# Gather-tile pools and job scheduling of the two sparse graph layers: one pool for neighbour rows, a separate tag for residual rows, and a slot budget in the work loop

A Trainium2 kernel in Tile, reviewed for correctness before it was run.

## The reference

~~~python
import numpy as np
import jax
import jax.numpy as jnp
def _softmax(x, axis=-1):
    return jax.nn.softmax(x, axis=axis)
def _gelu(x):
    return jax.nn.gelu(x, approximate=True)
def _silu(x):
    return jax.nn.silu(x)
def _sigmoid(x):
    return jax.nn.sigmoid(x)
def _layernorm(x, axis=-1, eps=1e-5):
    m = jnp.mean(x, axis=axis, keepdims=True)
    v = jnp.var(x, axis=axis, keepdims=True)
    return (x - m) / jnp.sqrt(v + eps)
def _scatter_add(tgt, idx, src, axis=0):
    return tgt.at[idx].add(src)
def _segment_sum(src, seg, n):
    return jax.ops.segment_sum(src, seg, n)
kernel_name = 'mk_adj_resnorm_d2_adj_1024_f61994'
def setup_inputs(seed: int = 0):
    np.random.seed(seed)
    _w = jnp.asarray
    def _rec_inputs():
        import jax
        import jax.numpy as jnp
        _gk = jax.random.key(seed)
        x = -0.0002928 + 1 * jax.random.normal(jax.random.fold_in(_gk, 1), (2708, 1024), jnp.float32)
        _w = (1.0 + jnp.arange(2708, dtype=jnp.float32)) ** -0.5
        _w = _w / _w.mean()
        _pij = jnp.clip(0.0014771 * _w[:, None] * _w[None, :], 0.0, 1.0)
        _a = jax.random.uniform(jax.random.fold_in(_gk, 2), (2708, 2708)) < _pij
        _af = _a.astype(jnp.float32)
        adj = _af
        return x, adj
    x, adj = _rec_inputs()
    def _L0_gnn_setup():
        import jax, jax.numpy as jnp
        import numpy as np
        import math
        SENT_DIM = 1024
        N_SENT = 4096
        key = jax.random.key(seed)
        ks = jax.random.split(key, 8)
        D = SENT_DIM
        s = 1.0 / math.sqrt(D)
        return {'sent_embed': jax.random.normal(ks[0], (N_SENT, D), dtype=jnp.float32), 'adj_tensor': jax.random.randint(ks[1], (N_SENT, N_SENT), 0, 2).astype(jnp.float32), 'W_q': jax.random.uniform(ks[2], (D, D), jnp.float32, -s, s), 'b_q': jax.random.uniform(ks[3], (D,), jnp.float32, -s, s), 'W_k': jax.random.uniform(ks[4], (D, D), jnp.float32, -s, s), 'b_k': jax.random.uniform(ks[5], (D,), jnp.float32, -s, s), 'W_v': jax.random.uniform(ks[6], (D, D), jnp.float32, -s, s), 'b_v': jax.random.uniform(ks[7], (D,), jnp.float32, -s, s)}
    _L0_gnn_all = _L0_gnn_setup()
    _L0_gnn_in = {k: v for k, v in _L0_gnn_all.items() if k in ('W_q', 'b_q', 'W_k', 'b_k', 'W_v', 'b_v', )}
    del _L0_gnn_all
    def _L1_gnn_setup():
        import jax, jax.numpy as jnp
        import numpy as np
        N = 8192
        IN_FEATURES = 1024
        OUT_FEATURES = 1024
        key = jax.random.key(seed)
        k_x, k_adj, k_w, k_b = jax.random.split(key, 4)
        x = jax.random.normal(k_x, (N, IN_FEATURES), dtype=jnp.float32)
        adj = jax.random.uniform(k_adj, (N, N), dtype=jnp.float32)
        stdv = 1.0 / np.sqrt(OUT_FEATURES)
        weight = jax.random.uniform(k_w, (IN_FEATURES, OUT_FEATURES), dtype=jnp.float32, minval=-stdv, maxval=stdv)
        bias = jax.random.uniform(k_b, (OUT_FEATURES,), dtype=jnp.float32, minval=-stdv, maxval=stdv)
        return {'x': x, 'adj': adj, 'weight': weight, 'bias': bias}
    _L1_gnn_all = _L1_gnn_setup()
    _L1_gnn_in = {k: v for k, v in _L1_gnn_all.items() if k in ('weight', 'bias', )}
    del _L1_gnn_all
    return {
        "x": x,
        "adj": adj,
        "L0_gnn_W_q": _L0_gnn_in["W_q"],
        "L0_gnn_b_q": _L0_gnn_in["b_q"],
        "L0_gnn_W_k": _L0_gnn_in["W_k"],
        "L0_gnn_b_k": _L0_gnn_in["b_k"],
        "L0_gnn_W_v": _L0_gnn_in["W_v"],
        "L0_gnn_b_v": _L0_gnn_in["b_v"],
        "L1_gnn_weight": _L1_gnn_in["weight"],
        "L1_gnn_bias": _L1_gnn_in["bias"],
    }
def reference(x, adj, L0_gnn_W_q, L0_gnn_b_q, L0_gnn_W_k, L0_gnn_b_k, L0_gnn_W_v, L0_gnn_b_v, L1_gnn_weight, L1_gnn_bias):
    import jax
    import jax.numpy as jnp
    def _L0_gnn_ref(sent_embed, adj_tensor, W_q, b_q, W_k, b_k, W_v, b_v):
        import jax, jax.numpy as jnp
        import numpy as np
        import math
        SENT_DIM = 1024
        N_SENT = 4096
        q = sent_embed @ W_q.T + b_q
        k = sent_embed @ W_k.T + b_k
        v = sent_embed @ W_v.T + b_v
        scale = 1.0 / math.sqrt(sent_embed.shape[-1])
        z = scale * (q @ k.T)
        spare_z = z * adj_tensor
        spare_z = jnp.where(spare_z == 0.0, jnp.asarray(-10000.0, spare_z.dtype), spare_z)
        attn = jax.nn.softmax(spare_z, axis=1)
        out = attn @ v
        return jax.nn.relu(out)
    def _L1_gnn_ref(x, adj, weight, bias):
        import jax, jax.numpy as jnp
        import numpy as np
        N = 8192
        IN_FEATURES = 1024
        OUT_FEATURES = 1024
        support = jnp.matmul(x, weight)
        output = jnp.matmul(adj, support)
        return output + bias
    x = _layernorm(x + _L0_gnn_ref(x, adj, L0_gnn_W_q, L0_gnn_b_q, L0_gnn_W_k, L0_gnn_b_k, L0_gnn_W_v, L0_gnn_b_v), axis=-1)
    x = _layernorm(x + _L1_gnn_ref(x, adj, L1_gnn_weight, L1_gnn_bias), axis=-1)
    return x
~~~

## The kernel before

This version deadlocked:

~~~text
DeadlockException: Deadlock detected!
Tile bias1_4701 (needed by I-4702, InstDMACopy from kernel.py::779) is waiting for a slot of tag 'bias' of pool 'hub' (bufs=1); all of that tag's slots are held by bias_bc_1486.
Tile g_2679 (needed by I-2682, InstDMACopy from kernel.py::384) is waiting for a slot of tag 'g' (without tag= or offset=, a tile's tag is its name) of pool 'g2' (bufs=3); all of that tag's slots are held by g_2554, g_2625, g_2671.
If the tiles on a line above must be live at the same time, raise bufs= for their tag or give some of them another tag.
  line 1097, in kernel: with _tile.TileContext(nc) as tc:
~~~

Parts that the change does not touch are left out, as marked.

~~~python
import math
from contextlib import ExitStack
import concourse.bass as bass
import concourse.tile as tile
from concourse import mybir
from concourse._compat import with_exitstack
from concourse.masks import make_identity
F32 = mybir.dt.float32
BF16 = mybir.dt.bfloat16
I32 = mybir.dt.int32
U16 = mybir.dt.uint16
U8 = mybir.dt.uint8
AF = mybir.ActivationFunctionType
ALU = mybir.AluOpType
AX = mybir.AxisListType
PSUM = bass.MemoryType.PSUM
DRAM = bass.MemoryType.DRAM
P = 128
EPS = 1e-5
MASKED = -10000.0
HALF = 512
HUB = 32
SLOTS = [23, 11, 8, 7, 6, 5, 5, 4, 4, 4, 3, 3, 3, 3, 2, 2, 2, 2, 1, 1, 1, 0]
PIECE = 6
KEYS = 24
RANGES = 6
CLASSES = list(range(1, 14)) + [15, 17, 20, 24]
EARLY = 12
SORT = 7
G1, G2 = 10, 3
REC = 28
ROW, DEG = 24, 25
# ... lines 33 to 54 left out
def sparse_part(ctx, tc, x, xT, adj, wqT, wkT, wvT, bq, bk, bv, w1, b1, out):
    nc = tc.nc
    N, D = x.shape
    DC = D // P
    NH = D // HALF
    scale = 1.0 / math.sqrt(D)
    NB = (N + P - 1) // P
    assert NB == len(SLOTS)
    rows = [min(P, N - b * P) for b in range(NB)]
    NBP = NB * P
    G = P // HUB
    GW = N // G
    assert GW * G == N
    HC = -(-GW // P)
# ... lines 69 to 71 left out
    HT = -(-GW * G // D)
    cut = [GW * t // HT for t in range(HT + 1)]
    hub_parts = [(cut[t], cut[t + 1] - cut[t]) for t in range(HT)]
    YW = D + 4
    last = [b for b in range(NB) if SLOTS[b] == 0]
    single = [b for b in range(NB) if SLOTS[b] == 1]
    dram = ctx.enter_context(tc.tile_pool(name="scratch", bufs=1, space=DRAM))
    y_d = dram.tile([N, YW], F32, name="y_d")
    x1_d = dram.tile([N, D], F32, name="x1_d")
    tab_d = dram.tile([NBP, REC], I32, name="tab_d")
    flags = ctx.enter_context(tc.tile_pool(name="flags", bufs=1))
    flag = flags.tile([1, 1], I32, name="flag")
    es = ExitStack()
    with es, tc.manual_schedule():
        const = es.enter_context(tc.tile_pool(name="const", bufs=1))
        stat = es.enter_context(tc.tile_pool(name="stat", bufs=4))
        wm_pool = tc.alloc_tile_pool(name="wm", bufs=1, side="right", reuse_waits="tile")
        wv_pool = tc.alloc_tile_pool(name="wv", bufs=1, side="right", reuse_waits="tile")
        wk_pool = tc.alloc_tile_pool(name="wk", bufs=1, side="right")
        p_o = es.enter_context(tc.tile_pool(name="p_o", bufs=4, space=PSUM))
        p_tr = es.enter_context(tc.tile_pool(name="p_tr", bufs=2, space=PSUM))
        p_mm = es.enter_context(tc.tile_pool(name="p_mm", bufs=2, space=PSUM))
        lists = tc.alloc_tile_pool(name="lists", bufs=1)
        la = tc.alloc_tile_pool(name="la", bufs=3)
        wb = tc.alloc_tile_pool(name="wb", bufs=1)
        def load_rows(dst, src, r0, n, queue=nc.sync):
            m = n // 16 * 16
            queue.dma_start(out=dst[:m], in_=src[r0:r0 + m])
            if m < n:
                queue.dma_start(out=dst[m:n], in_=src[r0 + m:r0 + n])
        bq_sb = const.tile([P, DC], F32, name="bq_sb")
        bk_sb = const.tile([P, DC], F32, name="bk_sb")
        nc.sync.dma_start(out=bq_sb, in_=bq)
        nc.sync.dma_start(out=bk_sb, in_=bk)
        wq_i = wm_pool.tile([P, DC, D], F32, name="wq_i", tag="m")
        wk_i = wk_pool.tile([P, DC, D], F32, name="wk_i")
# ... lines 108 to 111 left out
        ident = const.tile([P, P], F32, name="ident")
        make_identity(nc, ident)
        ones = const.tile([P, P], F32, name="ones")
        nc.vector.memset(ones, 1.0)
        negh = const.tile([P, 1], F32, name="negh")
        nc.vector.memset(negh, -0.5)
        xb_bc = const.tile([P, D], F32, name="xb_bc")
        xbT = const.tile([P, DC], F32, name="xbT")
        tabs = const.tile([P, NB, REC], I32, name="tabs")
        degs = const.tile([P, NB], F32, name="degs")
        valid = const.tile([P, NB, ROW], F32, name="valid")
        nms = const.tile([P, NB], F32, name="nms")
        nc.vector.memset(nms, 0.0)
        hub_row = const.tile([P, 1], I32, name="hub_row")
        hub_i = const.tile([P, 1], I32, name="hub_i")
        u_col = const.tile([P, DC], F32, name="u_col")
        y_col = const.tile([P, DC], F32, name="y_col")
        bqk = const.tile([P, 1], F32, name="bqk")
        beta = const.tile([P, 1], F32, name="beta")
        iota = lists.tile([P, N], U16, name="iota")
        nc.gpsimd.iota(iota, pattern=[[1, N]], base=1, channel_multiplier=0,
                       allow_small_or_imprecise_dtypes=True)
        own_i = lists.tile([P, NB], I32, name="own_i")
        nc.gpsimd.iota(own_i, pattern=[[P, NB]], base=0, channel_multiplier=1)
        own = lists.tile([P, NB], F32, name="own")
        lower = lists.tile([P, P], F32, name="lower")
# ... lines 138 to 140 left out
        same = const.tile([P, HUB], F32, name="same")
# ... lines 142 to 144 left out
        alike = const.tile([P, P], F32, name="alike")
        for g in range(G):
            nc.vector.tensor_copy(alike[:, g * HUB:(g + 1) * HUB], same)
        def bcast_rows(dst, col):
            for g in range(DC // 4):
                tr = p_tr.tile([P, 4, P], F32, name="tr")
# ... lines 151 to 154 left out
        junk = lists.tile([P, N], U8, name="junk")
        cnt = lists.tile([P, NB], F32, name="cnt")
        neg = lists.tile([P, NB], F32, name="neg")
        keys = lists.tile([P, NB, KEYS], F32, name="keys")
# ... lines 159 to 163 left out
        def load_adj():
            b = len(loaded)
            if b < NB:
                a = la.tile([P, N], F32, name="a")
# ... lines 168 to 170 left out
        def list_columns():
# ... lines 172 to 177 left out
            few = lists.tile([P, 8 * (len(cuts) - 1)], F32, name="few", bufs=2)
# ... lines 179 to 185 left out
        b_bc = la.tile([P, N], F32, name="a")
# ... lines 187 to 189 left out
        wq_o = wv_pool.tile([P, DC, D], F32, name="wq_o", tag="v")
        wk_o = wb.tile([P, DC, D], F32, name="wk_o")
        def flip_w(dst, src):
            n = 0
            for c in range(DC):
                for g in range(DC // 4):
                    tr = p_tr.tile([P, 4, P], F32, name="tr")
# ... lines 197 to 218 left out
        xa = tc.alloc_tile_pool(name="xa", bufs=2, side="right", reuse_waits="tile")
        xs = xa.tile([P, DC, NB], F32, name="xs", bufs=1)
        junka = xa.tile([P, P], F32, name="junka", bufs=1)
        junkc = xa.tile([P, D], U8, name="junkc", bufs=1)
        xts = []
        def load_x():
# ... lines 225 to 228 left out
            xt = xa.tile([P, DC, P], F32, name="xt")
# ... lines 230 to 236 left out
        m_sb = wm_pool.tile([P, DC, D], F32, name="m_sb", tag="m")
        done = 0
        for i in range(DC):
            for h in range(NH):
                hs = slice(h * HALF, (h + 1) * HALF)
                po = p_o.tile([P, HALF], F32, name="po")
# ... lines 243 to 249 left out
        y_bc = xa.tile([P, D], F32, name="y_bc", bufs=1)
        u_bc = xa.tile([P, D], F32, name="u_bc", bufs=1)
        bcast_rows(y_bc, y_col)
        bcast_rows(u_bc, u_col)
        mm = p_mm.tile([P, HALF], F32, name="mm")
# ... lines 255 to 257 left out
        def load_xn():
            b = len(xns)
            if b < NB:
                xn = xa.tile([P, D], F32, name="xn", bufs=1)
# ... lines 262 to 264 left out
        def y_block(b):
# ... lines 266 to 272 left out
            yo = xa.tile([P, YW], F32, name="yo")
            nc.gpsimd.memset(yo[:, D:YW], 0.0)
            for h in range(NH):
                hs = slice(h * HALF, (h + 1) * HALF)
                po = p_o.tile([P, HALF], F32, name="po")
# ... lines 278 to 294 left out
        NK = len(CLASSES) + 2
        NKB = NK * NB
        deg = lists.tile([P, NB], F32, name="deg")
        hot = lists.tile([P, NK, NB], F32, name="hot")
        hot_f = hot.rearrange("p k b -> p (k b)")
        def sort_begin():
            got = lists.tile([P, NB, KEYS], F32, name="got")
            nc.vector.tensor_scalar(got, keys, 0.0, None, op0=ALU.is_gt)
            capn = lists.tile([P, NB], F32, name="capn")
            nc.vector.tensor_reduce(capn, got, AX.X, ALU.add)
            nc.vector.tensor_tensor(capn, capn, cnt, op=ALU.not_equal)
            nc.vector.scalar_tensor_tensor(capn, neg, 0.0, capn, op0=ALU.is_gt, op1=ALU.max)
            nc.vector.scalar_tensor_tensor(deg, capn, 10000.0, cnt, op0=ALU.mult, op1=ALU.add)
            past = lists.tile([P, NB], F32, name="past")
            nc.vector.tensor_scalar(past, own, float(N), float(NK - 2), op0=ALU.is_ge, op1=ALU.add)
            kk = lists.tile([P, NB], F32, name="kk")
            nc.vector.memset(kk, 0.0)
            for least in CLASSES:
                nc.vector.scalar_tensor_tensor(kk, deg, float(least), kk, op0=ALU.is_ge, op1=ALU.add)
            nc.vector.tensor_sub(kk, past, kk)
            for k in range(NK):
                nc.vector.tensor_scalar(hot[:, k, :], kk, float(k), None, op0=ALU.is_equal)
        def sort_end():
            before = p_mm.tile([P, HALF], F32, name="mm")
            nc.tensor.matmul(before[:, :NKB], lower, hot_f, start=True, stop=True)
            total = p_mm.tile([P, HALF], F32, name="mm")
            nc.tensor.matmul(total[:, :NKB], ones, hot_f, start=True, stop=True)
            one_row = lists.tile([P, NKB], F32, name="one_row")
            nc.vector.memset(one_row, 1.0)
            upto = lists.tile([P, NKB], F32, name="upto")
# ... lines 325 to 328 left out
            pos = lists.tile([P, NB], F32, name="pos")
            nc.vector.tensor_reduce(pos, upto.rearrange("p (k b) -> p b k", b=NB), AX.X, ALU.add)
            pos_i = lists.tile([P, NB], I32, name="pos_i")
            nc.vector.tensor_copy(pos_i, pos)
            rec = lists.tile([P, NB, REC], I32, name="rec")
            nc.vector.memset(rec[:, :, ROW:], 0)
            own1 = lists.tile([P, NB], F32, name="own1")
            nc.vector.tensor_scalar_add(own1, own, 1.0)
            fill = lists.tile([P, NB, ROW], F32, name="fill")
            nc.vector.scalar_tensor_tensor(fill, keys, 0.0, own1.unsqueeze(2).to_broadcast([P, NB, ROW]),
                                           op0=ALU.is_equal, op1=ALU.mult)
            nc.vector.scalar_tensor_tensor(rec[:, :, 0:ROW], keys, -1.0, fill, op0=ALU.add, op1=ALU.add)
            nc.vector.tensor_copy(rec[:, :, ROW], own)
            nc.vector.tensor_copy(rec[:, :, DEG], deg)
            spacer = lists.tile([P, 1], F32, name="spacer")
            for b in range(NB):
                nc.gpsimd.memset(spacer, 0.0)
                put = nc.gpsimd.indirect_dma_start(
                    out=tab_d[:, :], out_offset=bass.IndirectOffsetOnAxis(ap=pos_i[:, b:b + 1], axis=0),
                    in_=rec[:, b, :], in_offset=None)
                tc.declare_no_dep(put.ins, group="tab", reason="disjoint rows: positions are unique")
                tc.add_to_no_dep_group("tab", put.ins)
            nc.sync.dma_start(out=tabs, in_=tab_d.rearrange("(b p) e -> p b e", p=P))
            for g in range(G):
                nc.sync.dma_start(out=hub_row[g * HUB:(g + 1) * HUB], in_=tab_d[0:HUB, ROW:ROW + 1])
            for g in range(G):
                gs = slice(g * HUB, (g + 1) * HUB)
                nc.vector.tensor_scalar(hub_i[gs], hub_row[gs], float(G), float(g), op0=ALU.mult, op1=ALU.add)
            nc.vector.tensor_copy(degs, tabs[:, :, DEG])
            for j in range(ROW):
                nc.vector.tensor_scalar(valid[:, :, j], degs, float(j), None, op0=ALU.is_gt)
        for b in range(SORT):
# ... lines 361 to 370 left out
        hp = es.enter_context(tc.tile_pool(name="hub", bufs=1, reuse_waits="tile"))
        wp = es.enter_context(tc.tile_pool(name="work", bufs=2, reuse_waits="tile"))
        g1 = es.enter_context(tc.tile_pool(name="g1", bufs=G1, reuse_waits="tile"))
        gps = [g1]
        late = []
        turn_g = [0]
        bias_bc = hp.tile([P, D], F32, name="bias_bc", tag="bias")
        junkv = hp.tile([P, D], U8, name="junkv")
        junks = hp.tile([P, D], U8, name="junks")
        def g_tile(shape=None):
            turn_g[0] += 1
            return gps[turn_g[0] % len(gps)].tile([P, D] if shape is None else shape, F32, name="g", tag="g")
        def gather_at(src, at, n, dst):
            nc.gpsimd.indirect_dma_start(out=dst[:n], out_offset=None, in_=src,
                                         in_offset=bass.IndirectOffsetOnAxis(ap=at, axis=0))
            return dst
        def gather(src, b, word, n):
            return gather_at(src, tabs[:n, b, word:word + 1], n, g_tile())
        def gather_y(b):
            yg = late[0].tile([P, YW], F32, name="yg", bufs=2)
            return gather_at(y_d[:, :], tabs[:rows[b], b, ROW:ROW + 1], rows[b], yg)
        def scatter(dst, b, n, src, group):
            put = nc.gpsimd.indirect_dma_start(
                out=dst, out_offset=bass.IndirectOffsetOnAxis(ap=tabs[:n, b, ROW:ROW + 1], axis=0),
                in_=src[:n], in_offset=None)
            tc.declare_no_dep(put.ins, group=group, reason="disjoint rows: a row's number is in one record")
            tc.add_to_no_dep_group(group, put.ins)
        def flip(r, part=None):
            rT = wp.tile([P, DC, P], F32, name="rT")
            if part is not None:
                tr = p_tr.tile([P, 4, P], F32, name="tr")
# ... lines 402 to 404 left out
                nc.scalar.copy(rT[:, :, :HUB], hub)
            lo = 0 if part is None else HUB
            for g in range(DC // 4):
                tr = p_tr.tile([P, 4, P], F32, name="tr")
# ... lines 409 to 411 left out
                nc.scalar.copy(rT[:, g * 4:g * 4 + 4, lo:], tr[:, :, lo:])
            return rT
        def norm_begin(t, sm, n):
            nm = stat.tile([P, 1], F32, name="lnm")
            nc.vector.tensor_scalar_mul(nm[:n], sm[:n], -1.0 / D)
            vs = stat.tile([P, 1], F32, name="vs")
            nc.scalar.activation(junks[:n], t[:n], AF.Square, bias=nm[:n], accum_out=vs[:n])
            return nm, vs
        def norm_end(t, nm, vs, n):
            ve = stat.tile([P, 1], F32, name="ve")
            nc.vector.tensor_scalar(ve[:n], vs[:n], 1.0 / D, EPS, op0=ALU.mult, op1=ALU.add)
            rstd = stat.tile([P, 1], F32, name="rstd")
            nc.gpsimd.tensor_tensor(rstd[:n], ve[:n], negh[:n], ALU.pow)
            nmr = stat.tile([P, 1], F32, name="nmr")
# ... lines 426 to 430 left out
        def attend(b, got):
            J, n = SLOTS[b], rows[b]
            parts = -(-J // PIECE)
            cut = [J * i // parts for i in range(parts + 1)]
            yg = gather_y(b)
            for i in range(parts):
                j0, m = cut[i], cut[i + 1] - cut[i]
                xg = [gather(x, b, j0 + j, n) for j in range(m)]
                yield
                s = stat.tile([P, PIECE], F32, name="s")
                for j in range(m):
                    score(yg, xg[j], s[:n, j:j + 1], n)
                z = stat.tile([P, PIECE], F32, name="z")
                nc.vector.scalar_tensor_tensor(z[:n, :m], s[:n, :m], yg[:n, D:D + 1], valid[:n, b, j0:j0 + m],
                                               op0=ALU.add, op1=ALU.mult)
                e = stat.tile([P, PIECE], F32, name="e")
                nc.vector.tensor_scalar(e[:n, :m], z[:n, :m], 0.0, MASKED, op0=ALU.is_equal, op1=ALU.mult)
                nc.vector.tensor_add(z[:n, :m], z[:n, :m], e[:n, :m])
                nm = nms[:n, b:b + 1] if parts == 1 else stat.tile([P, 1], F32, name="nm", bufs=6)[:n]
                nc.vector.tensor_reduce(nm, z[:n, :m], AX.X, ALU.max, negate=True)
                if i:
                    both = nms[:n, b:b + 1] if i == parts - 1 else stat.tile([P, 1], F32, name="nm", bufs=6)[:n]
                    nc.vector.tensor_tensor(both, nm, nm_past, op=ALU.min)
                    nm = both
                    turn = stat.tile([P, 1], F32, name="turn")
                    nc.scalar.activation(turn[:n], nm_past, AF.Exp, bias=nm, scale=-1.0)
                den = stat.tile([P, 1], F32, name="den")
                pr = stat.tile([P, PIECE], F32, name="pr")
# ... lines 459 to 462 left out
                if i == parts - 1:
                    rden = stat.tile([P, 1], F32, name="rden")
# ... lines 465 to 470 left out
                else:
                    r = wp.tile([P, D], F32, name="r", bufs=4)
# ... lines 473 to 480 left out
        def attend_one(b):
            n = rows[b]
            xg = gather(x, b, 0, n)
            rest = stat.tile([P, 1], F32, name="rest")
            nc.vector.tensor_scalar(rest[:n], valid[:n, b, 0:1], -1.0, 1.0, op0=ALU.mult, op1=ALU.add)
            r = wp.tile([P, D], F32, name="r", bufs=4)
# ... lines 487 to 489 left out
        def check_one(b):
# ... lines 491 to 494 left out
            s = stat.tile([P, 1], F32, name="s1")
            score(yg, xg, s[:n], n)
            nc.vector.tensor_add(s[:n], s[:n], yg[:n, D:D + 1])
            e = stat.tile([P, 1], F32, name="e1")
# ... lines 499 to 503 left out
        def finish0(b, po, xr):
            n = rows[b]
            t = late[0].tile([P, D], F32, name="t", bufs=3)
# ... lines 507 to 510 left out
            sm = stat.tile([P, 1], F32, name="sm")
# ... lines 512 to 518 left out
        a0 = hp.tile([P, GW], F32, name="a0")
        aT = hp.tile([P, HC, P], F32, name="aT")
        pT = hp.tile([P, HC, P], F32, name="pT")
        y0T = hp.tile([P, DC, HUB], F32, name="y0T")
        part = hp.tile([P, D], F32, name="part")
        gather_at(adj.rearrange("n (g k) -> (n g) k", g=G), hub_i, P, a0)
        x0 = gather_at(x, hub_row, P, g_tile())
        def hub_flip(dst, src):
            for k0 in range(0, HC, 4):
                tr = p_tr.tile([P, 4, P], F32, name="tr")
# ... lines 529 to 535 left out
        def hub_x():
            x0T = g_tile([P, DC, HUB])
            for g in range(DC // 4):
                tr = p_tr.tile([P, 4, P], F32, name="tr")
# ... lines 540 to 543 left out
            cc0 = stat.tile([P, 1], F32, name="cc0", bufs=1)
# ... lines 545 to 548 left out
        def hub_y(x0T):
            tr = p_tr.tile([P, 4, P], F32, name="tr")
# ... lines 551 to 567 left out
        def hub_scores(k):
            while k and hub_steps and len(sc_done) < len(hub_steps):
                t, d = hub_steps[len(sc_done)]
                k0, nk = hub_parts[t]
                if d == 0:
                    sc.append(p_mm.tile([P, HALF], F32, name="mm"))
# ... lines 574 to 576 left out
                if d == DC - 1:
                    nc.vector.scalar_tensor_tensor(a0[:, k0:k0 + nk], sc[t][:, :nk], cc0, a0[:, k0:k0 + nk],
                                                   op0=ALU.add, op1=ALU.mult)
                sc_done.append(1)
                k -= 1
        sc_done = []
        def hub_softmax():
# ... lines 584 to 586 left out
            top = stat.tile([P, 1], F32, name="top", bufs=1)
            nc.vector.tensor_reduce(top, a0, AX.X, ALU.max)
            tr = p_tr.tile([P, 4, P], F32, name="tr")
            nc.tensor.transpose(tr[:, 0, :], top.to_broadcast([P, P]), ident)
            tops = stat.tile([P, HUB], F32, name="tops", bufs=1)
            nc.vector.tensor_reduce(tops, tr[:, 0, :].rearrange("p (g r) -> p r g", g=G), AX.X, ALU.max)
            nm0 = stat.tile([P, 1], F32, name="nm0", bufs=1)
            nc.vector.scalar_tensor_tensor(junkv[:, :HUB], tops, -1.0, same, op0=ALU.mult, op1=ALU.mult, accum_out=nm0)
            den = stat.tile([P, 1], F32, name="den0", bufs=1)
            nc.scalar.activation(a0, a0, AF.Exp, bias=nm0, accum_out=den)
            return den
        def hub_weights(den):
            mm = p_mm.tile([P, HALF], F32, name="mm")
            nc.tensor.matmul(mm[:, :1], alike, den, start=True, stop=True)
            rden = stat.tile([P, 1], F32, name="rden0", bufs=1)
            nc.vector.reciprocal(rden, mm[:, :1])
            nc.vector.tensor_scalar(a0, a0, rden, None, op0=ALU.mult)
        def hub_rows(lT, src):
            acc = [p_mm.tile([P, HALF], F32, name="mm") for _ in range(NH)]
            for k, (c0, n) in enumerate(hub_chunks):
                xc = []
                for g in range(G):
                    xc.append(g_tile())
                    load_rows(xc[g], src, g * GW + c0, n)
                yield
                for h in range(NH):
# ... lines 613 to 618 left out
            yield
        got = {}
        wv_sb = wv_pool.tile([P, DC, D], F32, name="wv_sb", tag="v")
        load_xm(G1 - 1)
        for b in range(SORT + 1, NB):
            y_block(b)
            i = b - SORT
            if i == 1:
                nc.sync.dma_start(out=wv_sb, in_=wvT.rearrange("(c p) n -> p c n", p=P))
                nc.sync.dma_start(out=bias_bc, in_=bv.to_broadcast([P, D]))
            if i == 4:
# ... lines 630 to 632 left out
            if 6 <= i <= 8:
                hub_scores(G1 - 1)
                load_xm(G1 - 1)
            if i == 9:
                den0 = hub_softmax()
# ... lines 638 to 647 left out
        for b in single[::-1]:
            got[b] = attend_one(b)
        late.append(tc.alloc_tile_pool(name="late", bufs=1, side="right", reuse_waits="tile"))
        gps.append(tc.alloc_tile_pool(name="g2", bufs=G2, side="right", reuse_waits="tile"))
        w1_sb = wm_pool.tile([P, DC, D], F32, name="w1_sb", tag="m")
        class Work:
            def __init__(self, jobs, make, cost):
                self.jobs, self.make, self.cost = list(jobs), make, cost
                self.running, self.issued = {}, []
            def issue(self):
                if self.jobs and not (self.issued and self.issued[-1] == self.jobs[0]):
                    b = self.jobs.pop(0)
                    if b not in self.running:
                        self.running[b] = self.make(b)
                    next(self.running[b])
                    self.issued.append(b)
            def take(self):
                if not self.issued:
                    self.issue()
                return self.issued.pop(0)
            def run(self, fillers, want):
                fillers = list(fillers)
                past = None
                while (self.jobs or self.issued) and want():
                    if past is not None and self.head() == past:
                        next(self.running[past])
                        past = None
                    b = self.take()
                    self.issue()
                    gen = self.running[b]
                    next(gen)
                    if past is not None:
                        next(self.running[past])
                    elif fillers:
                        next(fillers.pop(0))
                    next(gen)
                    past = b
                    want.spent(self.cost(b))
                while fillers:
                    next(fillers.pop(0))
                if past is not None:
                    next(self.running[past])
            def head(self):
                return self.issued[0] if self.issued else self.jobs[0] if self.jobs else None
        STEP = 14.7
        class Plan:
            def __init__(self, got):
                self.got, self.credit, self.need, self.turned = got, 0.0, None, set()
            def __call__(self):
                if self.need is not None and self.need not in self.got:
                    return True
                return self.credit > 0 and len([c for c in self.got if c not in self.turned]) < 3
            def spent(self, us):
                self.credit -= us
        def stage(order, work, got, turn, w, residual, end, end_cost, hooks):
            plan = Plan(got)
            for b in order[:2]:
                plan.need = b
                work.run([], plan)
            turned = {order[0]: turn(order[0])}
            plan.turned.add(order[0])
            ends = []
            for i, b in enumerate(order):
                xr = residual(b)
                if i + 1 < len(order):
                    turned[order[i + 1]] = turn(order[i + 1])
                    plan.turned.add(order[i + 1])
                po = []
                rT = turned.pop(b)
                if rT is not None:
                    for h in range(NH):
                        acc = p_o.tile([P, HALF], F32, name="po")
                        for c in range(DC):
                            nc.tensor.matmul(acc, rT[:, c, :], w[:, c, h * HALF:(h + 1) * HALF],
                                             start=(c == 0), stop=(c == DC - 1))
                        po.append(acc)
                    plan.credit += STEP - end_cost
                for hook in hooks.get(i, ()):
                    hook()
                if i > 1:
                    next(ends[i - 2])
                plan.need = order[i + 2] if i + 2 < len(order) else None
                work.run([ends[i - 1]] * 2 if i else [], plan)
                if i > 1:
                    next(ends[i - 2])
                ends.append(end(b, po, xr))
            plan.credit = 1e9
            plan.turned = set(order)
            next(ends[-2])
            work.run([ends[-1]] * 2, plan)
            next(ends[-2])
            next(ends[-1])
            next(ends[-1])
        def turn0(b):
            if b in last:
                rT = wp.tile([P, DC, P], F32, name="rT")
                nc.vector.tensor_copy(rT, xbT.unsqueeze(2).to_broadcast([P, DC, P]))
                return rT
            return flip(got[b], part if b == 0 else None)
        for b in last:
            got[b] = None
        order = last + single[::-1] + [17, 16, 15, 0, 14, 1, 13, 2, 12, 3, 11, 4, 10, 5, 9, 6, 8, 7]
        one = [("one", b) for b in single[::-1]]
        jobs = [17, 0, 16, 0, 15, 0, one[0], 0, 14, 1, one[1], 1, 13, 2, one[2], 2, 12, 3, 11, 3, 10, 4, 5, 9, 6, 8, 7]
        order = last + single[::-1] + [17, 16, 15, 0, 14, 1, 13, 2, 12, 3, 11, 10, 4, 5, 9, 6, 8, 7]
        def cost0(b):
            return 2.0 if isinstance(b, tuple) else 1.5 + 2.6 * SLOTS[b] / -(-SLOTS[b] // PIECE)
        def load_w1():
            nc.sync.dma_start(out=w1_sb, in_=w1.rearrange("(c p) n -> p c n", p=P))
        stage(order, Work(jobs, lambda b: check_one(b[1]) if isinstance(b, tuple) else attend(b, got), cost0), got,
              turn0, wv_sb, lambda b: gather(x, b, ROW, rows[b]), finish0, 3.3, {4: [load_w1]})
        def cover():
            cap = stat.tile([P, NB], F32, name="cap", bufs=1)
            for b in range(NB):
                nc.vector.memset(cap[:, b:b + 1], float(SLOTS[b]))
            nc.vector.memset(cap[:HUB, 0:1], 1e9)
            nc.vector.memset(nms[:HUB, 0:1], 0.0)
            if rows[-1] < P:
                nc.vector.memset(cap[:, NB - 1:NB], 1e9)
                nc.vector.memset(cap[:rows[-1], NB - 1:NB], float(SLOTS[-1]))
            over = stat.tile([P, NB], F32, name="over", bufs=1)
            nc.vector.tensor_tensor(over, degs, cap, op=ALU.is_gt)
            low = stat.tile([P, NB], F32, name="low", bufs=1)
            nc.vector.tensor_scalar(low, nms, 9000.0, None, op0=ALU.is_gt)
            nc.vector.tensor_add(over, over, low)
            some = stat.tile([P, 1], F32, name="some", bufs=1)
            nc.vector.tensor_reduce(some, over, AX.X, ALU.max)
            mm = p_tr.tile([P, 4, P], F32, name="tr")
            nc.tensor.matmul(mm[:, 0, :1], ones, some, start=True, stop=True)
            nc.vector.tensor_scalar(flag, mm[:1, 0, :1], 0.0, None, op0=ALU.is_gt)
        bias1 = hp.tile([P, D], F32, name="bias1", tag="bias")
        nc.sync.dma_start(out=bias1, in_=b1.to_broadcast([P, D]))
        got1 = {}
        def sum_rows(b):
            J, n = SLOTS[b], rows[b]
            parts = -(-J // PIECE)
            cut = [J * i // parts for i in range(parts + 1)]
            for i in range(parts):
                xg = [gather(x1_d[:, :], b, j, n) for j in range(cut[i], cut[i + 1])]
                yield
                for j in range(cut[i], cut[i + 1]):
                    if j == 0:
                        r = wp.tile([P, D], F32, name="r", bufs=4)
                        nc.vector.tensor_scalar(r[:n], xg[0][:n], valid[:n, b, 0:1], None, op0=ALU.mult)
                    else:
                        nc.vector.scalar_tensor_tensor(r[:n], xg[j - cut[i]][:n], valid[:n, b, j:j + 1], r[:n],
                                                       op0=ALU.mult, op1=ALU.add)
# ... lines 795 to 798 left out
        def finish1(b, po, xr):
            n = rows[b]
            t = late[0].tile([P, D], F32, name="t", bufs=3)
            for h in range(len(po)):
                hs = slice(h * HALF, (h + 1) * HALF)
                nc.vector.tensor_add(t[:n, hs], po[h][:n], bias1[:n, hs])
            yield
            sm = stat.tile([P, 1], F32, name="sm")
            nc.vector.scalar_tensor_tensor(t[:n], t[:n] if po else bias1[:n], 1.0, xr[:n], op0=ALU.mult, op1=ALU.add,
                                           accum_out=sm[:n])
            nm, vs = norm_begin(t, sm, n)
# ... lines 810 to 814 left out
        for b in last:
            got1[b] = None
        order = single[::-1] + last + [17, 16, 15, 0, 14, 1, 13, 2, 12, 3, 11, 4, 10, 5, 9, 6, 8, 7]
        jobs = single[::-1] + [17, 0, 16, 0, 15, 0, 14, 0, 1, 13, 1, 2, 12, 2, 3, 11, 3, 4, 10, 5, 9, 6, 8, 7]
        av1 = hub_rows(aT, x1_d)
        def step_av1():
            next(av1, None)
        stage(order, Work(jobs, sum_rows, lambda b: 0.3 + 1.4 * SLOTS[b] / -(-SLOTS[b] // PIECE)), got1,
              lambda b: None if b in last else flip(got1[b], part if b == 0 else None), w1_sb,
              lambda b: gather(x1_d[:, :], b, ROW, rows[b]), finish1, 3.3,
              {0: [step_av1], 1: [step_av1], 2: [step_av1], 3: [step_av1], 4: [step_av1], 5: [step_av1, step_av1],
               9: [cover]})
        for pool in (gps[1], late[0], wv_pool, wm_pool):
            pool.release()
    return flag
def dense_part(tc, x, xT, adj, adjT, wqT, wkT, wvT, bq, bk, bv, w1, b1, out):
    with ExitStack() as ctx:
        dense_body(ctx, tc, x, xT, adj, adjT, wqT, wkT, wvT, bq, bk, bv, w1, b1, out)
def dense_body(ctx, tc, x, xT, adj, adjT, wqT, wkT, wvT, bq, bk, bv, w1, b1, out):
    nc = tc.nc
    N, D = x.shape
    DC = D // P
    HALF = 512
    NH = D // HALF
# ... lines 839 to 841 left out
    if rest:
        if rest <= 64:
            rest += sizes.pop()
            first = (rest // 2 + 15) // 16 * 16
            sizes += [first, rest - first]
        else:
            sizes.append(rest)
    starts = [sum(sizes[:c]) for c in range(len(sizes))]
    NC = len(sizes)
    FULL = sizes.count(P)
    chunks = list(zip(starts, sizes))
    blocks = [list(range(c, min(c + 2, NC))) for c in range(0, NC, 2)]
    QB = 2 * P
    keys = [(k, min(HALF, N - k)) for k in range(0, N, HALF)]
    def span(t):
        q0 = starts[blocks[t][0]]
        return q0, sum(sizes[c] for c in blocks[t])
    dram = ctx.enter_context(tc.tile_pool(name="scratch", bufs=1, space=DRAM))
    v_d = dram.tile([N, D], F32, name="v_d")
    x1_d = dram.tile([N, D], F32, name="x1_d")
    const = ctx.enter_context(tc.tile_pool(name="const", bufs=1))
    stat = ctx.enter_context(tc.tile_pool(name="stat", bufs=4))
    negh = const.tile([P, 1], F32, name="negh")
    nc.vector.memset(negh, -0.5)
    def load_rows(dst, src, r0, n):
        m = n // 16 * 16
        nc.sync.dma_start(out=dst[:m], in_=src[r0:r0 + m])
        if m < n:
            nc.sync.dma_start(out=dst[m:n], in_=src[r0 + m:r0 + n])
    def layernorm(y, n):
        st = stat.tile([P, NH, nc.vector.BN_STATS_DIM], F32, name="st")
        for h in range(NH):
            nc.vector.bn_stats(st[:n, h, :], y[:n, h * HALF:(h + 1) * HALF])
        mv = stat.tile([P, nc.vector.BN_AGGR_DIM], F32, name="mv")
        nc.vector.bn_aggr(mv[:n], st[:n].rearrange("p h s -> p (h s)"))
        ve = stat.tile([P, 1], F32, name="ve")
        nc.vector.tensor_scalar_add(ve[:n], mv[:n, 1:2], EPS)
        rstd = stat.tile([P, 1], F32, name="rstd")
        nc.gpsimd.tensor_tensor(rstd[:n], ve[:n], negh[:n], ALU.pow)
        nc.vector.tensor_scalar(y[:n], y[:n], mv[:n, 0:1], rstd[:n], op0=ALU.subtract, op1=ALU.mult)
    with ExitStack() as layer0:
        keep = layer0.enter_context(tc.tile_pool(name="keep", bufs=1))
        kT = keep.tile([P, DC, N], F32, name="kT")
        wq_sb = keep.tile([P, DC, D], F32, name="wq_sb")
        bq_sb = keep.tile([P, DC], F32, name="bq_sb")
        bk_sb = keep.tile([P, DC], F32, name="bk_sb")
        with tc.tile_pool(name="projw", bufs=1) as wp, tc.tile_pool(name="projx", bufs=2) as xp, \
                tc.tile_pool(name="projp", bufs=4, space=PSUM) as pp:
            wk_sb = wp.tile([P, DC, D], F32, name="wk_sb")
            wv_sb = wp.tile([P, DC, D], F32, name="wv_sb")
            bv_sb = wp.tile([P, D], F32, name="bv_sb")
            def load_w(dst, src, c):
                nc.sync.dma_start(out=dst[:, c, :], in_=src[c * P:(c + 1) * P, :])
            for t in range(len(blocks)):
                q0, nq = span(t)
                xt = xp.tile([P, DC, QB], F32, name="xt")
# ... lines 898 to 912 left out
                for ch in blocks[t]:
                    r0, n = chunks[ch]
                    for h in range(NH):
                        hs = slice(h * HALF, (h + 1) * HALF)
                        ps = pp.tile([P, HALF], F32, name="ps")
# ... lines 918 to 920 left out
                        vo = xp.tile([P, HALF], F32, name="vo")
                        nc.vector.tensor_add(vo[:n], ps[:n], bv_sb[:n, hs])
                        nc.gpsimd.dma_start(out=v_d[r0:r0 + n, hs], in_=vo[:n])
                for d in range(DC):
                    ps = pp.tile([P, HALF], F32, name="ps")
# ... lines 926 to 930 left out
        qp = layer0.enter_context(tc.tile_pool(name="q", bufs=1))
        sp = layer0.enter_context(tc.tile_pool(name="s", bufs=4))
        wp = layer0.enter_context(tc.tile_pool(name="work", bufs=3))
        p_mm = layer0.enter_context(tc.tile_pool(name="p_mm", bufs=2, space=PSUM))
        p_tr = layer0.enter_context(tc.tile_pool(name="p_tr", bufs=2, space=PSUM))
        p_av = layer0.enter_context(tc.tile_pool(name="p_av", bufs=2 * NH, space=PSUM))
        def qproj(t):
            q0, nq = span(t)
            xq = qp.tile([P, DC, QB], F32, name="xq")
            nc.sync.dma_start(out=xq[:, :, :nq],
                              in_=xT[:, q0:q0 + nq].rearrange("(c p) n -> p c n", p=P))
            qT = qp.tile([P, DC, QB], F32, name="qT")
            for d in range(DC):
                ps = p_mm.tile([P, HALF], F32, name="mm")
# ... lines 945 to 949 left out
        ident = wp.tile([P, P], F32, name="ident", bufs=1)
        make_identity(nc, ident)
        def scores(t, qT):
            q0, _ = span(t)
            got = []
            for ch in blocks[t]:
                r0, n = chunks[ch]
                s = sp.tile([P, N], F32, name="s")
                load_rows(s, adj, r0, n)
                mx = stat.tile([P, len(keys)], F32, name="mx")
                for i, (k0, nk) in enumerate(keys):
                    ps = p_mm.tile([P, HALF], F32, name="mm")
# ... lines 962 to 966 left out
                    z = wp.tile([P, HALF], F32, name="z", bufs=1)
# ... lines 968 to 970 left out
                nm = stat.tile([P, 1], F32, name="nm")
                nc.vector.tensor_reduce(nm[:n], mx[:n], AX.X, ALU.max, negate=True)
                den = stat.tile([P, 1], F32, name="den")
# ... lines 974 to 976 left out
        def attend(t, soft):
            q0, nq = span(t)
            acc = [[p_av.tile([P, HALF], F32, name="acc") for _ in range(NH)] for _ in blocks[t]]
            def flip(c):
                k0, nk = chunks[c]
                tr = p_tr.tile([P, QB], F32, name="tr")
# ... lines 983 to 985 left out
                pT = wp.tile([P, QB], F32, name="pT")
# ... lines 987 to 992 left out
            for c in range(NC):
                k0, nk = chunks[c]
                v = wp.tile([P, D], F32, name="v")
# ... lines 996 to 1004 left out
            for j, ch in enumerate(blocks[t]):
                r0, n = chunks[ch]
                xr = wp.tile([P, D], F32, name="xr", bufs=1)
                load_rows(xr, x, r0, n)
                rden = stat.tile([P, 1], F32, name="rden")
                nc.vector.reciprocal(rden[:n], soft[j][1][:n])
                y = wp.tile([P, D], F32, name="y", bufs=2)
# ... lines 1012 to 1022 left out
    with tc.tile_pool(name="l1", bufs=1, reuse_waits="tile") as lp, \
            tc.tile_pool(name="p_h", bufs=4, space=PSUM) as p_h, \
            tc.tile_pool(name="p_o", bufs=4, space=PSUM) as p_o:
        x1 = lp.tile([P, NC, D], F32, name="x1")
        w1_sb = None
        def load_chunks(dst, src, cols):
            nc.sync.dma_start(out=dst[:, :FULL],
                              in_=src[:FULL * P, cols].rearrange("(c p) n -> p c n", p=P))
# ... lines 1031 to 1033 left out
        for t in range(len(blocks)):
            q0, nq = span(t)
            aT = lp.tile([P, NC, QB], F32, name="aT", bufs=2)
            load_chunks(aT[:, :, :nq], adjT, slice(q0, q0 + nq))
            if t == 0:
# ... lines 1039 to 1041 left out
                w1_sb = lp.tile([P, DC, D], F32, name="w1_sb")
                nc.sync.dma_start(out=w1_sb, in_=w1.rearrange("(c p) n -> p c n", p=P))
                b1_sb = lp.tile([P, D], F32, name="b1_sb")
                nc.sync.dma_start(out=b1_sb, in_=b1.to_broadcast([P, D]))
            hT = lp.tile([P, DC, QB], F32, name="hT", bufs=2)
            for d in range(DC):
                ph = p_h.tile([P, QB], F32, name="ph")
# ... lines 1049 to 1053 left out
            for ch in blocks[t]:
                r0, n = chunks[ch]
                y = lp.tile([P, D], F32, name="yo", bufs=2)
                for h in range(NH):
                    hs = slice(h * HALF, (h + 1) * HALF)
                    po = p_o.tile([P, HALF], F32, name="po")
# ... lines 1060 to 1066 left out
def kernel(**inputs):
# ... lines 1068 to 1092 left out
    for name, v in laid.items():
        arrays[f"in_{name}_dram"] = v
        args.append(nc.dram_tensor(f"in_{name}_dram", v.shape, _mybir.dt.from_np(v.dtype), kind="ExternalInput").ap())
    args.append(nc.dram_tensor("out_0_dram", x.shape, _mybir.dt.from_np(_np.dtype("float32")), kind="ExternalOutput").ap())
# ... lines 1097 to 1101 left out
~~~

## The change

The change puts all neighbour-row gathers and hub row loads in one ten-slot pool, instead of alternating between a ten-slot and a three-slot pool. The residual rows, which live from one step into the next, get their own tag `xr` with three slots in `late`. The work loop now finishes the previous job before it scores the next one whenever the two together exceed the available slots. In layer 1 the budget is reduced by the four slots the hub loads hold, up to step 6.

~~~diff
--- before.py
+++ after.py
@@ -370,23 +370,23 @@
         lists.release()
         hp = es.enter_context(tc.tile_pool(name="hub", bufs=1, reuse_waits="tile"))
         wp = es.enter_context(tc.tile_pool(name="work", bufs=2, reuse_waits="tile"))
         g1 = es.enter_context(tc.tile_pool(name="g1", bufs=G1, reuse_waits="tile"))
-        gps = [g1]
         late = []
-        turn_g = [0]
         bias_bc = hp.tile([P, D], F32, name="bias_bc", tag="bias")
         junkv = hp.tile([P, D], U8, name="junkv")
         junks = hp.tile([P, D], U8, name="junks")
         def g_tile(shape=None):
-            turn_g[0] += 1
-            return gps[turn_g[0] % len(gps)].tile([P, D] if shape is None else shape, F32, name="g", tag="g")
+            return g1.tile([P, D] if shape is None else shape, F32, name="g", tag="g")
         def gather_at(src, at, n, dst):
             nc.gpsimd.indirect_dma_start(out=dst[:n], out_offset=None, in_=src,
                                          in_offset=bass.IndirectOffsetOnAxis(ap=at, axis=0))
             return dst
         def gather(src, b, word, n):
             return gather_at(src, tabs[:n, b, word:word + 1], n, g_tile())
+        def gather_x(src, b):
+            xr = late[0].tile([P, D], F32, name="xr", bufs=G2)
+            return gather_at(src, tabs[:rows[b], b, ROW:ROW + 1], rows[b], xr)
         def gather_y(b):
             yg = late[0].tile([P, YW], F32, name="yg", bufs=2)
             return gather_at(y_d[:, :], tabs[:rows[b], b, ROW:ROW + 1], rows[b], yg)
         def scatter(dst, b, n, src, group):
@@ -647,9 +647,8 @@
         xa.release()
         for b in single[::-1]:
             got[b] = attend_one(b)
         late.append(tc.alloc_tile_pool(name="late", bufs=1, side="right", reuse_waits="tile"))
-        gps.append(tc.alloc_tile_pool(name="g2", bufs=G2, side="right", reuse_waits="tile"))
         w1_sb = wm_pool.tile([P, DC, D], F32, name="w1_sb", tag="m")
         class Work:
             def __init__(self, jobs, make, cost):
                 self.jobs, self.make, self.cost = list(jobs), make, cost
@@ -668,9 +667,10 @@
             def run(self, fillers, want):
                 fillers = list(fillers)
                 past = None
                 while (self.jobs or self.issued) and want():
-                    if past is not None and self.head() == past:
+                    head = self.head()
+                    if past is not None and (head == past or slots(past) + slots(head) > want.room()):
                         next(self.running[past])
                         past = None
                     b = self.take()
                     self.issue()
@@ -689,27 +689,33 @@
                     next(self.running[past])
             def head(self):
                 return self.issued[0] if self.issued else self.jobs[0] if self.jobs else None
         STEP = 14.7
+        def slots(b):
+            return 1 if isinstance(b, tuple) else -(-SLOTS[b] // -(-SLOTS[b] // PIECE))
         class Plan:
-            def __init__(self, got):
+            def __init__(self, got, hub_until):
                 self.got, self.credit, self.need, self.turned = got, 0.0, None, set()
+                self.step, self.hub_until = 0, hub_until
+            def room(self):
+                return G1 - G if self.step <= self.hub_until else G1
             def __call__(self):
                 if self.need is not None and self.need not in self.got:
                     return True
                 return self.credit > 0 and len([c for c in self.got if c not in self.turned]) < 3
             def spent(self, us):
                 self.credit -= us
-        def stage(order, work, got, turn, w, residual, end, end_cost, hooks):
-            plan = Plan(got)
+        def stage(order, work, got, turn, w, residual, end, end_cost, hooks, hub_until=-1):
+            plan = Plan(got, hub_until)
             for b in order[:2]:
                 plan.need = b
                 work.run([], plan)
             turned = {order[0]: turn(order[0])}
             plan.turned.add(order[0])
             ends = []
             for i, b in enumerate(order):
                 xr = residual(b)
+                plan.step = i
                 if i + 1 < len(order):
                     turned[order[i + 1]] = turn(order[i + 1])
                     plan.turned.add(order[i + 1])
                 po = []
@@ -754,9 +760,9 @@
             return 2.0 if isinstance(b, tuple) else 1.5 + 2.6 * SLOTS[b] / -(-SLOTS[b] // PIECE)
         def load_w1():
             nc.sync.dma_start(out=w1_sb, in_=w1.rearrange("(c p) n -> p c n", p=P))
         stage(order, Work(jobs, lambda b: check_one(b[1]) if isinstance(b, tuple) else attend(b, got), cost0), got,
-              turn0, wv_sb, lambda b: gather(x, b, ROW, rows[b]), finish0, 3.3, {4: [load_w1]})
+              turn0, wv_sb, lambda b: gather_x(x, b), finish0, 3.3, {4: [load_w1]})
         def cover():
             cap = stat.tile([P, NB], F32, name="cap", bufs=1)
             for b in range(NB):
                 nc.vector.memset(cap[:, b:b + 1], float(SLOTS[b]))
@@ -820,12 +826,12 @@
         def step_av1():
             next(av1, None)
         stage(order, Work(jobs, sum_rows, lambda b: 0.3 + 1.4 * SLOTS[b] / -(-SLOTS[b] // PIECE)), got1,
               lambda b: None if b in last else flip(got1[b], part if b == 0 else None), w1_sb,
-              lambda b: gather(x1_d[:, :], b, ROW, rows[b]), finish1, 3.3,
+              lambda b: gather_x(x1_d[:, :], b), finish1, 3.3,
               {0: [step_av1], 1: [step_av1], 2: [step_av1], 3: [step_av1], 4: [step_av1], 5: [step_av1, step_av1],
-               9: [cover]})
-        for pool in (gps[1], late[0], wv_pool, wm_pool):
+               9: [cover]}, 6)
+        for pool in (late[0], wv_pool, wm_pool):
             pool.release()
     return flag
 def dense_part(tc, x, xT, adj, adjT, wqT, wkT, wvT, bq, bk, bv, w1, b1, out):
     with ExitStack() as ctx:
~~~

## The check

The check is the build for the chip, then a run in the instruction-level simulator with its race detector on. The run must end, and the outputs must be finite and agree with the reference within bounds. The ways it can end:

A. it passes
B. a data race: two accesses to the same memory (SBUF, PSUM or DRAM) that nothing orders, a PSUM bank conflict among them
C. a semaphore race: a wait that different increments can meet, or an increment or clear that is not ordered with a wait and can change what the wait sees
D. deadlock or hang: instructions wait on each other for ever, whether the build finds the cycle, the simulator stops, or the run times out
E. NaN or inf turns up in an output or on the way
F. wrong values: finite, but they differ from the reference by more than the check allows
G. a read of memory that was never written or still holds another tile's data, or an access out of bounds
H. the build refuses the kernel: no space, an operand or instruction that the hardware rules do not allow, or a check of the builder such as low-precision accumulation
I. the chip stops the program with an error

## The review, before the run

The code runs under `tc.manual_schedule()`, so the main risk is an in-order engine waiting for a slot that only a later instruction frees.

**Tag `g`, 10 slots, layer 0.** `self.issue()` places the gathers of the next job c on the gpsimd queue while past job p and current job b still hold rows.
- The scores of b need only rows gathered earlier, and p's last step follows them, so a gather waiting on p proceeds.
- A gather waiting on b's last step would hang if c's scores came before that step on VectorE. The new test `slots(past) + slots(head) > want.room()` moves that step ahead of them.
- Worked case, jobs 10, 4, 5 with 3, 6 and 5 rows: 3+6 fits. Job 5 needs five slots, but one is free and job 10 returns three, so its last gather waits on job 4. The next trip sees 6+5 = 11 > 10 and finishes job 4 first.
- Each `run` ends by stepping `past`, so at most one prefetched job (at most 6 rows) crosses a step boundary.

**Generator parity.** For p=0, b=16, jobs[0]=0, `issue()` performs block 0's last step and the later `next(self.running[past])` performs its gather. With the early finish, `issue()` gathers directly. Both give the same number of `next` calls, and no block appears twice in a row in `jobs`.

**Tag `g`, layer 1 with the hub.** `hub_rows` holds G = 4 tiles from one hook to the next. There are HC = 6 chunks, and the hooks make seven calls, the last two at step 5.
- Room is 6 through step 6, and 4+6 = 10 fits exactly.
- At hook k+1 the matmuls of the old chunk are emitted before the four new loads, so those loads wait only on work already emitted.
- `sum_rows` reads its rows right after the gather yield. Block 16 plus the next part of block 0 plus the hub (2+6+4 = 12) therefore resolves inside the trip.

**Tag `xr`, 3 slots.** It is gathered at step i and last read by the second filler of `ends[i - 1]` in step i+1. At most two are live when a new one is written.

**`yg`, `t`, `r`, `rT`.**
- `yg` (2 slots): block 0 keeps one slot across its parts. The other slot's last reader, in the score step, is already emitted when the next `yg` is gathered.
- `t` (3 slots) has two live.
- `r` (4 slots): layer 0 step 0 reaches blocks 19, 18, 17 and 0, exactly four. Layer 1 step 2 reaches 17, 16, 15 and 0, also four. Neither reaches five.
- `rT` (2 slots) is freed by the previous step's matmuls.

**PSUM.** The hub accumulators take both `p_mm` buffers in layer 1, and `cover` uses `p_tr`. Each block's two `po` tiles are drained one step later, which fits the four buffers.

**Other gpsimd work.** `norm_end`'s power op is on gpsimd. The visible `next` calls and the shape of `finish1` put it before that step's `run`, so a blocked gather cannot sit ahead of a power op that VectorE or ScalarE needs to free the slot. The scatter comes after the run.

**Space and release.** `g2` (3×4096 bytes per partition) goes and `xr` (3×4096) arrives, so the total is unchanged. The release order `late`, `wv`, `wm` is still last-in, first-out. `bias1` shares one slot with `bias_bc` and only waits for the last `finish0`.

**Names and reads.** `slots`, `room` and `hub_until` exist before they are called, and `head` cannot be None inside the loop. `gather_x` writes `rows[b]` rows and the visible consumer `finish1` reads `[:n]`. Data, indices and arithmetic order are otherwise unchanged, so numerics and uninitialised reads carry over.

**Least trusted place.** The hub phase of layer 1 fills the pool to exactly ten and was never reached by the previous build. The hidden bodies of `attend`, `check_one` and `finish0` must also contain the yields and engines assumed here.

A 0.73, B 0.02, C 0.01, D 0.13, E 0.01, F 0.04, G 0.02, H 0.03, I 0.01

Forecast: A

## The result

The version passed the check.

## Why

The earlier try is the main evidence. In that version the holders `g_2554`, `g_2625` and `g_2671` come first in code order and `g_2679` comes later. `g_2679`, a gather issued in `gather_at`, waited for one of the three slots of `g2` that those holders kept. The report also names `bias1`, created after `bias_bc` and waiting for it. The `bias` lines are unchanged and the new version passes, so the sharing of that tag was not itself the fault. It is read here as the layer 1 load waiting behind a layer 0 that could not finish.

The old allocator chose a pool with `gps[turn_g[0] % len(gps)]`. Once `g2` existed, every second tile from `g_tile` came from a pool of three, whether it was for a neighbour row or a residual row, and however many slots of `g1` were free. Now `g_tile` draws only on `g1`, and residual rows use `xr`.

**Prefetch in layer 0.** `self.issue()` places the next job's gathers before the current job is scored.
- Jobs 10, 4 and 5 need 3, 6 and 5 rows of ten. If 10 is still the past job of the same `run` while 4 is current, the two hold nine, so job 5 gets one slot at once and three more by the time 10 ends. If an earlier `run` has already ended 10, job 5 gets four at once. Either way its last gather waits for 4.
- On the next trip `slots(past) + slots(head) > want.room()` is 6 + 5 > 10. The last step of 4 is therefore emitted before the scores of 5.
- With the old test `self.head() == past`, the scores of 5 would come first. If the hidden last step of 4 holds the final read of all its rows on the same engine, that is a cycle. Not run.

**Hub phase of layer 1.** `hub_rows` holds four tiles between hooks, and the largest piece is block 0's six rows, so 4 + 6 = 10 fits.
- `GW` is 677 and `HC` is 6. Seven calls of `step_av1` run at steps 0 to 5, and the last call emits the matmuls of the last chunk.
- On each later call the old chunk's matmuls are emitted before the new loads, so those loads wait only on work already in the queues.
- `sum_rows` reads all rows of a piece in the step right after its first `yield`, so the rows of `past` are read before the next job is scored. The reduced budget through step 6 looks like margin here rather than a need.
- A `g1` of nine could leave block 0's last gather waiting for a hub tile whose matmul comes at a later hook. Not run.

**Residual rows.** `residual(b)` is called at step i, and the visible reader in `finish1` is the second filler of `work.run([ends[i - 1]] * 2 if i else [], plan)` at step i+1. One earlier row plus the new one are live, against three slots.

**Generators.** When `past` is finished early, the following `issue()` reaches the gather directly. Otherwise `issue()` may perform the last step and the later `next(self.running[past])` the gather. The number of steps is the same, and no block stands twice in a row in `jobs`. An extra or missing `next` would shift every later step of that block against the loop, so its gathers and the reads that free slots would be emitted at other places in the queues.

**Space.** Three tiles of 4096 bytes per partition leave with `g2`, and three arrive as `xr`.

The evidence does not settle whether the single pool, the `xr` tag and the slot test were each needed, because they arrived together. It also does not identify which gathers the three holders were. The bodies of `attend`, `check_one` and `finish0` are partly left out, so their yields are inferred.

## On a chip

The pass covers one input set, and nothing shown times the kernel, so whether ten slots for neighbour and hub rows, with three kept apart for residual rows, cost speed on a chip against thirteen shared ones is open. The unchanged scatters rely on `tc.declare_no_dep` and unique row numbers. The Trainium skill's page "DMA: Bandwidth & Descriptors" says a repeated destination index within one scatter keeps only one writer's data, so that code rests on the uniqueness its reasons state.

## The review in hindsight

The forecast was right. The deciding step was to follow three jobs at once, the past, the current and the prefetched one, and to ask which engine emits the freeing read first. The worked case of jobs 10, 4 and 5 shows where the new test acts: "The next trip sees 6+5 = 11 > 10" is, in substance, the point where the last step of 4 is moved ahead of the scores of 5. The hub count of 4+6 against ten slots and the observation that `sum_rows` reads its rows right after the gather closed the other tight place.

Two points are loose. "At most two are live when a new one is written" does not say whether the new row is counted: by the review's own trace one earlier row is still unread, and the new one makes two. Either reading fits the three slots. The statement that the hub phase "was never reached by the previous build" is an inference; the deadlock report does not say how far layer 1 was scheduled, but the `bias1` load it names as waiting stands before the layer 1 hub loads in the code and on the same `nc.sync` queue, which supports it.

The review says that `bias1` "only waits for the last `finish0`", but does not tie this to the `bias` line of the old report to separate cause from consequence. The chance left on D was fair, given how much of `attend` and `finish0` is left out.

## What to carry to other kernels

When gathers are prefetched on an in-order queue, count the slots of the past, current and next job together, and check that the read which frees a slot is emitted before the instruction that waits for the blocked gather. Choosing pools by a counter can make the smallest pool the limit; in the deadlocked version the gather reported as waiting was on the three-slot pool. Tiles that live across steps should have their own tag, or be counted together with the other tiles of the tag they share, with a count of how many overlap. In a deadlock report with several lines, look for the one that explains the others.
